# A change to a kernel

A Trainium2 kernel in Tile for eight cores. Each change is traced through the code before it is run; then its result is given, and at the end why.

## The inputs

From the reference program:

~~~python
kernel_name = 'mk_seq_preln_d1_jaxref_r4_1f2186'
~~~

The reference program's inputs, by name, type and shape, before any split over the cores:

~~~text
L0_attn_x: bfloat16 [1, 4096, 512]
L0_attn_A_log: bfloat16 [512, 16]
L0_attn_D: bfloat16 [512]
L0_attn_x_proj_w: bfloat16 [160, 512]
L0_attn_dt_proj_w: bfloat16 [512, 128]
L0_attn_dt_proj_b: bfloat16 [512]
L0_ffn_router_logits: bfloat16 [512, 8]
L0_ffn_gating_einsum: bfloat16 [8, 2, 512, 512]
L0_ffn_linear: bfloat16 [8, 512, 512]
L0_ffn_per_expert_scale: bfloat16 [8]
L0_ffn_router_scale: bfloat16 [512]
~~~

## The kernel

This version passes the check below. Lines that stand in the diff are not repeated here, as marked.

~~~python
import concourse.tile as tile
import concourse.bass as bass
from concourse import mybir
# ... lines 4 to 15 stand in the diff
        "L0_ffn_gating_einsum": (MESH, None, None, None),
    }
def kernel(tc, ins, outs):
    nc = tc.nc
# ... lines 20 to 300 stand in the diff
~~~

## The check

Each version is built for the chip and then run in the instruction-level simulator with its race detector on. The run must end, and the outputs must be finite and agree with the reference within bounds. A version can fail by a data race, a semaphore race, a deadlock, NaN or inf, wrong values, a read of memory that it has not written, or a refusal by the build. The simulator fills memory that was never written with NaN and refuses most reads of bytes that still belong to an earlier tile. Tile gives a tile its slot at its first write; tiles of one tag take their slots in the order in which the code first writes them, while other ready work may be reordered; a deadlock over slots is found when the kernel is built.

## Change 1, to the kernel above

~~~diff
--- before.py
+++ after.py
@@ -4,12 +4,15 @@
 from concourse.kernels.custom_comms.mesh import tile_mesh_allgather_device, tile_mesh_alltoall_device
 F32 = mybir.dt.float32
 BF = mybir.dt.bfloat16
-I32 = mybir.dt.int32
 OP = mybir.AluOpType
 AF = mybir.ActivationFunctionType
 AX = mybir.AxisListType
+ET = mybir.EngineType
 G = [list(range(8))]
 MESH = ("core_a", "core_b", "hbm")
+CH = [128, 128, 128, 128]
+NC = len(CH)
+BASE = [8 * sum(CH[:c]) for c in range(NC)]
 def input_shard_spec():
     return {
         "L0_attn_A_log": (MESH, None),
@@ -20,281 +23,443 @@
     x = ins["L0_attn_x"]
     out = outs[0]
     pid = nc.sync.partition_id()
-    with tc.sbuf_pool(name="w", bufs=1) as W, tc.sbuf_pool(name="per", bufs=1) as S:
-        pro_cm = tc.sbuf_pool(name="pro", bufs=1)
-        P = pro_cm.__enter__()
-        nhalf = S.tile([128, 1], F32, name="nhalf")
+    dld = [nc.dram_tensor(f"dld{c}", [64, 8, n], F32) for c, n in enumerate(CH)]
+    bcd = [nc.dram_tensor(f"bcd{c}", [32, 8, n], F32) for c, n in enumerate(CH)]
+    ogd = [nc.dram_tensor(f"ogd{c}", [n, 8, 512], BF) for c, n in enumerate(CH)]
+    with tc.sbuf_pool(name="w", bufs=1) as W, tc.sbuf_pool(name="sc", bufs=2) as A:
+        early_cm = tc.sbuf_pool(name="early", bufs=1)
+        E = early_cm.__enter__()
+        xb = W.tile([128, NC, 512], BF, name="xb")
+        wx = E.tile([128, 512], BF, name="wx")
+        wbc = E.tile([32, 512], BF, name="wbc")
+        wdt = E.tile([128, 4, 128], BF, name="wdt")
+        brow = W.tile([1, 8, 2, 64], BF, name="brow")
+        gl = E.tile([128, 8, 512], BF, name="gl")
+        dbc = W.tile([128, 512], BF, name="dbc")
+        alog = E.tile([8, 128], BF, name="alog")
+        rw = E.tile([128, 4, 8], BF, name="rw")
+        rs = E.tile([4, 128], BF, name="rs")
+        pes = W.tile([128, 8], BF, name="pes")
+        def ldx(c):
+            n = CH[c]
+            nc.sync.dma_start(out=xb[0:n, c, :], in_=x[0, bass.ds(pid * n + BASE[c], n), :])
+        nc.scalar.dma_start(out=wx[:], in_=ins["L0_attn_x_proj_w"][0:128, :])
+        nc.scalar.dma_start(out=wdt[:], in_=ins["L0_attn_dt_proj_w"].rearrange("(a p) r -> p a r", p=128))
+        ldx(0)
+        nc.sync.dma_start(out=wbc[:], in_=ins["L0_attn_x_proj_w"][128:160, :])
+        for k in range(2):
+            nc.sync.dma_start(out=brow[:, :, k, :], in_=ins["L0_attn_dt_proj_b"].rearrange("(o s d) -> o s d", o=1, s=8))
+        nc.sync.dma_start(out=gl[:], in_=ins["L0_ffn_gating_einsum"][0].rearrange("g (a p) f -> p (g a) f", p=128))
+        nc.sync.dma_start(out=alog[:], in_=ins["L0_attn_A_log"].rearrange("(j d) n -> j (d n)", j=8))
+        nc.sync.dma_start(out=dbc[:], in_=ins["L0_attn_D"][:].partition_broadcast(128))
+        for c in range(1, NC):
+            ldx(c)
+        nc.sync.dma_start(out=rw[:], in_=ins["L0_ffn_router_logits"].rearrange("(a p) e -> p a e", p=128))
+        nc.sync.dma_start(out=rs[:], in_=ins["L0_ffn_router_scale"].rearrange("(a p) -> a p", p=128))
+        nc.sync.dma_start(out=pes[:], in_=ins["L0_ffn_per_expert_scale"][:].partition_broadcast(128))
+        nhalf = W.tile([128, 1], F32, name="nhalf")
+        idb = W.tile([128, 128], BF, name="idb")
+        idf = W.tile([128, 128], F32, name="idf")
+        seld = W.tile([128, 8, 128], BF, name="seld")
+        idd = W.tile([128, 2, 128], BF, name="idd")
+        sel32 = W.tile([128, 4, 32], F32, name="sel32")
+        ones = W.tile([1, 128], BF, name="ones")
         nc.vector.memset(nhalf[:], -0.5)
-        def rsqrt(o, i, eps):
-            nc.vector.tensor_scalar(o, i, eps, None, OP.add)
-            nc.gpsimd.tensor_tensor(o, o, nhalf[:], OP.pow)
-        xb = P.tile([128, 4, 512], BF, name="xb")
-        for q in range(4):
-            nc.sync.dma_start(out=xb[:, q, :], in_=x[0, bass.ds(pid * 128 + q * 1024, 128), :])
-        wx = P.tile([128, 512], BF, name="wx")
-        wbc = P.tile([64, 512], BF, name="wbc")
-        wdt = P.tile([128, 4, 128], BF, name="wdt")
-        nc.scalar.dma_start(out=wx[:], in_=ins["L0_attn_x_proj_w"][0:128, :])
-        nc.scalar.dma_start(out=wbc[0:32, :], in_=ins["L0_attn_x_proj_w"][128:160, :])
-        nc.scalar.dma_start(out=wbc[32:64, :], in_=ins["L0_attn_x_proj_w"][128:160, :])
-        nc.scalar.dma_start(out=wdt[:], in_=ins["L0_attn_dt_proj_w"].rearrange("(a p) r -> p a r", p=128))
-        alog = P.tile([8, 128], BF, name="alog")
-        nc.scalar.dma_start(out=alog[:], in_=ins["L0_attn_A_log"].rearrange("(j d) n -> j (d n)", j=8))
-        bt = P.tile([8, 2, 64], BF, name="bt")
-        for k in range(2):
-            nc.scalar.dma_start(out=bt[:, k, :], in_=ins["L0_attn_dt_proj_b"].rearrange("(s d) -> s d", s=8))
-        gl = P.tile([128, 8, 512], BF, name="gl")
-        nc.sync.dma_start(out=gl[:], in_=ins["L0_ffn_gating_einsum"][0].rearrange("g (a p) f -> p (g a) f", p=128))
-        rw = P.tile([128, 4, 8], BF, name="rw")
-        nc.scalar.dma_start(out=rw[:], in_=ins["L0_ffn_router_logits"].rearrange("(a p) e -> p a e", p=128))
-        rs = P.tile([4, 128], BF, name="rs")
-        nc.scalar.dma_start(out=rs[:], in_=ins["L0_ffn_router_scale"].rearrange("(a p) -> a p", p=128))
-        dbc = P.tile([128, 512], BF, name="dbc")
-        nc.scalar.dma_start(out=dbc[:], in_=ins["L0_attn_D"][:].partition_broadcast(128))
-        pes = S.tile([128, 8], BF, name="pes")
-        nc.scalar.dma_start(out=pes[:], in_=ins["L0_ffn_per_expert_scale"][:].partition_broadcast(128))
-        lin = W.tile([128, 8, 4, 512], BF, name="lin")
-        for e in range(8):
-            nc.sync.dma_start(out=lin[:, e], in_=ins["L0_ffn_linear"][e].rearrange("(a p) f -> p a f", p=128))
-        idb = S.tile([128, 128], BF, name="idb")
-        idf = S.tile([128, 128], F32, name="idf")
-        seld = S.tile([128, 8, 128], BF, name="seld")
-        selb = S.tile([64, 2, 128], BF, name="selb")
-        idd = P.tile([128, 2, 128], BF, name="idd")
-        sel8 = S.tile([128, 8], F32, name="sel8")
-        if True:
-            C = P
-            it = C.tile([128, 128], F32, name="it")
-            t1 = C.tile([128, 1024], BF, name="t1")
-            kw = dict(allow_small_or_imprecise_dtypes=True)
-            nc.gpsimd.iota(it[:, 0:128], pattern=[[-1, 128]], base=0, channel_multiplier=1, **kw)
-            nc.vector.tensor_scalar(idf[:], it[:, 0:128], 0.0, None, OP.is_equal)
-            nc.vector.tensor_copy(idb[:], idf[:])
-            it2 = C.tile([128, 2, 2, 64], F32, name="it2")
-            nc.gpsimd.iota(it2[:], pattern=[[-64, 2], [0, 2], [-1, 64]], base=0, channel_multiplier=1, **kw)
-            nc.vector.tensor_scalar(idd[:], it2[:].rearrange("p a b c -> p a (b c)"), 0.0, None, OP.is_equal)
-            it3 = C.tile([128, 8, 8, 16], BF, name="it3")
+        nc.vector.memset(ones[:], 1.0)
+        kw = dict(allow_small_or_imprecise_dtypes=True)
+        it = E.tile([128, 128], F32, name="it")
+        nc.gpsimd.iota(it[:], pattern=[[-1, 128]], base=0, channel_multiplier=1, **kw)
+        nc.vector.tensor_scalar(idf[:], it[:], 0.0, None, OP.is_equal)
+        nc.vector.tensor_copy(idb[:], idf[:])
+        it2 = E.tile([128, 2, 2, 64], F32, name="it2")
+        nc.gpsimd.iota(it2[:], pattern=[[-64, 2], [0, 2], [-1, 64]], base=0, channel_multiplier=1, **kw)
+        nc.vector.tensor_scalar(idd[:], it2[:].rearrange("p a b c -> p a (b c)"), 0.0, None, OP.is_equal)
+        def consts():
+            t1 = E.tile([128, 1024], BF, name="t1")
+            it3 = E.tile([128, 8, 8, 16], BF, name="it3")
             nc.gpsimd.iota(it3[:], pattern=[[-8, 8], [-1, 8], [0, 16]], base=0, channel_multiplier=1, **kw)
             i3 = it3[:].rearrange("p a b c -> p (a b c)")
-            sd = seld[:].rearrange("p a b -> p (a b)")
             nc.vector.tensor_scalar(t1[:], i3, 0.0, None, OP.is_equal)
-            nc.vector.scalar_tensor_tensor(sd, i3, 64.0, t1[:], OP.is_equal, OP.add)
-            it4 = C.tile([64, 2, 8, 16], F32, name="it4")
-            nc.gpsimd.iota(it4[:], pattern=[[-16, 2], [0, 8], [-1, 16]], base=0, channel_multiplier=1, **kw)
-            i4 = it4[:].rearrange("p a b c -> p (a b c)")
-            nc.vector.tensor_scalar(t1[0:64, 0:256], i4, 0.0, None, OP.is_equal)
-            nc.vector.scalar_tensor_tensor(selb[:].rearrange("p a b -> p (a b)"), i4, 32.0, t1[0:64, 0:256], OP.is_equal, OP.add)
-            it5 = C.tile([128, 8], F32, name="it5")
-            nc.gpsimd.iota(it5[:], pattern=[[-16, 8]], base=0, channel_multiplier=1, **kw)
-            nc.vector.tensor_scalar(t1[:, 0:8], it5[:], 0.0, None, OP.is_ge)
-            nc.vector.scalar_tensor_tensor(sel8[:], it5[:], 15.0, t1[:, 0:8], OP.is_le, OP.mult)
-        wxT = P.tile([128, 4, 128], BF, name="wxT")
-        wbcT = P.tile([128, 4, 64], BF, name="wbcT")
-        wdtT = P.tile([128, 8, 2, 64], BF, name="wdtT")
-        asc = S.tile([128, 8], F32, name="asc")
-        bias = P.tile([128, 8], F32, name="bias")
-        rwf = S.tile([128, 4, 8], F32, name="rwf")
+            nc.vector.scalar_tensor_tensor(seld[:].rearrange("p a b -> p (a b)"), i3, 64.0, t1[:], OP.is_equal, OP.add)
+            it5 = E.tile([128, 4, 32], F32, name="it5")
+            t2 = E.tile([128, 128], F32, name="t2")
+            nc.gpsimd.iota(it5[:], pattern=[[128, 4], [-16, 32]], base=0, channel_multiplier=1, **kw)
+            i5 = it5[:].rearrange("p a b -> p (a b)")
+            nc.vector.tensor_scalar(t2[:], i5, 0.0, None, OP.is_ge)
+            nc.vector.scalar_tensor_tensor(sel32[:].rearrange("p a b -> p (a b)"), i5, 15.0, t2[:], OP.is_le, OP.mult)
+        wxT = W.tile([128, 4, 128], BF, name="wxT")
+        wbcT = W.tile([128, 4, 32], BF, name="wbcT")
+        wdtT = W.tile([128, 8, 2, 64], BF, name="wdtT")
+        asc = W.tile([128, 8], F32, name="asc")
+        rwf = W.tile([128, 4, 8], F32, name="rwf")
         wg = W.tile([128, 8, 4, 1024], BF, name="wg")
-        xd = S.tile([128, 4, 512], F32, name="xd")
-        recd = S.tile([128, 8, 512], BF, name="recd")
-        recu = S.tile([128, 8, 512], BF, name="recu")
-        recb = S.tile([64, 8, 512], BF, name="recb")
-        with tc.psum_pool(name="pps", bufs=1) as PP:
-            uh = P.tile([128, 4, 512], BF, name="uh")
-            ul = P.tile([128, 4, 512], BF, name="ul")
-            for q in range(4):
-                st = P.tile([128, 6], F32, name="st", bufs=4)
-                mv = P.tile([128, 2], F32, name="mv", bufs=4)
-                rstd = P.tile([128, 1], F32, name="rstd", bufs=4)
-                nc.vector.bn_stats(st[:], xb[:, q, :])
-                nc.vector.bn_aggr(mv[:], st[:])
-                rsqrt(rstd[:], mv[:, 1:2], 1e-5)
-                u = P.tile([128, 512], F32, name="u", bufs=2)
-                nc.vector.tensor_scalar(u[:], xb[:, q, :], mv[:, 0:1], rstd[:], OP.subtract, OP.mult)
-                nc.scalar.copy(uh[:, q, :], u[:])
-                nc.vector.tensor_sub(ul[:, q, :], u[:], uh[:, q, :])
-                nc.gpsimd.tensor_mul(xd[:, q, :], u[:], dbc[:])
-                nc.gpsimd.tensor_add(xd[:, q, :], xd[:, q, :], xb[:, q, :])
-            tp = PP.tile([128, 4, 128], BF, name="tp", bufs=2)
-            for a in range(4):
-                nc.tensor.transpose(tp[:, a, :], wx[:, a * 128:(a + 1) * 128], idb[:])
-            nc.scalar.copy(wxT[:], tp[:])
-            tp = PP.tile([128, 4, 128], BF, name="tp", bufs=2)
-            for a in range(4):
-                nc.tensor.transpose(tp[:, a, 0:64], wbc[:, a * 128:(a + 1) * 128], idb[0:64, 0:64])
-            nc.scalar.copy(wbcT[:], tp[:, :, 0:64])
-            tp = PP.tile([128, 4, 128], BF, name="tp", bufs=2)
-            for a in range(4):
-                nc.tensor.transpose(tp[:, a, :], wdt[:, a, :], idb[:])
-            for k in range(2):
-                nc.scalar.copy(wdtT[:, :, k, :], tp[:].rearrange("p a (s d) -> p (a s) d", s=2))
-            sm = PP.tile([128, 128], BF, name="sm")
-            nc.tensor.transpose(sm[:, 0:8], alog[:], idb[0:8, 0:8])
-            nc.tensor.transpose(sm[:, 16:24], bt[:].rearrange("p a b -> p (a b)"), idb[0:8, 0:8])
-            nc.tensor.transpose(sm[:, 32:36], rs[:], idb[0:4, 0:4])
-            nc.scalar.activation(asc[:], sm[:, 0:8], AF.Exp)
-            nc.vector.tensor_scalar(asc[:], asc[:], -1.0, None, OP.mult)
-            nc.vector.tensor_copy(bias[:], sm[:, 16:24])
-            rsT = P.tile([128, 4], F32, name="rsT")
-            nc.vector.tensor_scalar(rsT[:], sm[:, 32:36], float(512.0 ** -0.5), None, OP.mult)
-            for a in range(4):
-                nc.vector.tensor_scalar(rwf[:, a, :], rw[:, a, :], rsT[:, a:a + 1], None, OP.mult)
-            uT = P.tile([128, 4, 2, 512], BF, name="uT")
-            for a in range(4):
-                tpu = PP.tile([128, 2, 512], BF, name="tpu", bufs=2)
+        hlast = W.tile([128, 8], F32, name="hlast")
+        with tc.psum_pool(name="qps", bufs=1) as Q:
+            def bank(tag, shape, dt=F32):
+                return Q.tile(shape, dt, name=tag, bufs=2)
+            xds, recus, BCs = {}, {}, {}
+            def prologue(c):
+                n = CH[c]
+                st = A.tile([128, 6], F32, name="st")
+                mv = A.tile([128, 2], F32, name="mv")
+                rstd = A.tile([128, 1], F32, name="rstd")
+                xc = xb[0:n, c, :]
+                nc.vector.bn_stats(st[0:n], xc)
+                nc.vector.bn_aggr(mv[0:n], st[0:n])
+                nc.vector.tensor_scalar(rstd[0:n], mv[0:n, 1:2], 1e-5, None, OP.add)
+                nc.gpsimd.tensor_tensor(rstd[0:n], rstd[0:n], nhalf[0:n], OP.pow)
+                yield
+                u = A.tile([128, 512], F32, name="u", bufs=1)
+                uh = A.tile([128, 512], BF, name="uh", bufs=1)
+                ul = A.tile([128, 512], BF, name="ul", bufs=1)
+                nc.vector.tensor_scalar(u[0:n], xc, mv[0:n, 0:1], rstd[0:n], OP.subtract, OP.mult)
+                nc.scalar.copy(uh[0:n], u[0:n])
+                nc.vector.tensor_sub(ul[0:n], u[0:n], uh[0:n])
+                yield
+                uT = A.tile([128, 4, 2, n], BF, name="uT", bufs=1)
                 for k, src in enumerate((uh, ul)):
-                    for q in range(4):
-                        nc.tensor.transpose(tpu[:, k, q * 128:(q + 1) * 128], src[:, q, a * 128:(a + 1) * 128], idb[:])
-                nc.vector.tensor_copy(uT[:, a], tpu[:])
-            ps_r = PP.tile([128, 512], F32, name="psa", bufs=2)
-            ps_b = PP.tile([128, 512], F32, name="psa", bufs=2)
-            for a in range(4):
+                    tp = bank("gp", [128, 4, n], BF)
+                    for a in range(4):
+                        nc.tensor.transpose(tp[:, a, :], src[0:n, a * 128:(a + 1) * 128], idb[0:n, 0:n])
+                    if k:
+                        nc.vector.tensor_copy(uT[:, :, k, :], tp[:])
+                    else:
+                        nc.scalar.copy(uT[:, :, k, :], tp[:])
+                yield
+                ps_r = bank("up", [128, n])
+                ps_b = bank("up", [32, n])
+                for dst, w in ((ps_r, wxT), (ps_b, wbcT)):
+                    for k in range(2):
+                        for a in range(4):
+                            nc.tensor.matmul(dst[:], w[:, a, :], uT[:, a, k, :], start=(a + k == 0), stop=(a + k == 4))
+                drh = A.tile([128, n], BF, name="drh", bufs=1)
+                drl = A.tile([128, n], BF, name="drl", bufs=1)
+                nc.scalar.copy(drh[:], ps_r[:])
+                nc.vector.tensor_sub(drl[:], ps_r[:], drh[:])
+                paybc = A.tile([32, n], F32, name="paybc", bufs=1)
+                nc.scalar.copy(paybc[:], ps_b[:])
+                yield
+                sp = A.tile([128, 8, n], F32, name="sp", bufs=1)
+                payu = A.tile([128, 8, n], BF, name="payu", bufs=1)
+                for hf in range(2):
+                    ps = bank("gp", [128, 4, n])
+                    for i in range(4):
+                        s = 4 * hf + i
+                        nc.tensor.matmul(ps[:, i, :], brow[:, s].rearrange("p a b -> p (a b)"), ones[:, 0:n], start=True, stop=False)
+                        lw = wdtT[:, s].rearrange("p a b -> p (a b)")
+                        nc.tensor.matmul(ps[:, i, :], lw, drh[:], start=False, stop=False)
+                        nc.tensor.matmul(ps[:, i, :], lw, drl[:], start=False, stop=True)
+                    nc.scalar.activation(sp[:, 4 * hf:4 * hf + 4, :], ps[:], AF.Softplus)
+                for hf in range(2):
+                    pu = bank("up", [128, 4, n])
+                    for i in range(4):
+                        s = 4 * hf + i
+                        for k in range(2):
+                            nc.tensor.matmul(pu[:, i, :], idd[:, s % 2, :], uT[:, s // 2, k, :], start=(k == 0), stop=(k == 1))
+                    sl = slice(4 * hf, 4 * hf + 4)
+                    nc.vector.tensor_mul(payu[0:64, sl, :], sp[0:64, sl, :], pu[0:64])
+                    nc.vector.tensor_mul(sp[64:128, sl, :], sp[64:128, sl, :], pu[64:128])
+                tile_mesh_alltoall_device(tc, dld[c][:], sp[0:64], replica_groups=G)
+                yield
+                nc.scalar.copy(payu[64:128], sp[64:128])
+                nc.vector.tensor_sub(payu[64:128], sp[64:128], payu[64:128])
+                recu = A.tile([128, 8, n], BF, name="recu")
+                tile_mesh_allgather_device(tc, bcd[c][:], paybc[:], "R p f -> S p R f", replica_groups=G)
+                tile_mesh_alltoall_device(tc, recu[:], payu[:], replica_groups=G)
+                recus[c] = recu
+                yield
+                xd = A.tile([128, 512], F32, name="xd")
+                nc.gpsimd.tensor_mul(xd[0:n], u[0:n], dbc[0:n])
+                nc.gpsimd.tensor_add(xd[0:n], xd[0:n], xc)
+                xds[c] = xd
+                yield
+            def ldbc(c):
+                T = 8 * CH[c]
+                r = []
                 for k in range(2):
-                    nc.tensor.matmul(ps_r[:], wxT[:, a, :], uT[:, a, k, :], start=(a + k == 0), stop=(a + k == 4))
-            for a in range(4):
+                    t = A.tile([128, T], F32, name="Bq" if k == 0 else "Cq")
+                    nc.sync.dma_start(out=t[:], in_=bcd[c][16 * k:16 * k + 16].rearrange("p r t -> p (r t)").unsqueeze(0).broadcast_to([8, 16, T]))
+                    r.append(t)
+                BCs[c] = r
+            def wprep():
+                tp = bank("gp", [128, 4, 128], BF)
+                for a in range(4):
+                    nc.tensor.transpose(tp[:, a, :], wx[:, a * 128:(a + 1) * 128], idb[:])
+                nc.scalar.copy(wxT[:], tp[:])
+                tp = bank("gp", [128, 4, 128], BF)
+                for a in range(4):
+                    nc.tensor.transpose(tp[:, a, :], wdt[:, a, :], idb[:])
                 for k in range(2):
-                    nc.tensor.matmul(ps_b[0:64, :], wbcT[:, a, :], uT[:, a, k, :], start=(a + k == 0), stop=(a + k == 4))
-            drh = P.tile([128, 512], BF, name="drh")
-            drl = P.tile([128, 512], BF, name="drl")
-            nc.scalar.copy(drh[:], ps_r[:])
-            nc.vector.tensor_sub(drl[:], ps_r[:], drh[:])
-            paybc = P.tile([64, 512], BF, name="paybc")
-            nc.scalar.copy(paybc[:], ps_b[0:64, :])
-            nc.vector.tensor_sub(paybc[32:64, :], ps_b[32:64, :], paybc[32:64, :])
-            payd = P.tile([128, 8, 512], BF, name="payd", tag="pay", bufs=2)
-            payu = P.tile([128, 8, 512], BF, name="payu", tag="pay", bufs=2)
-            for s in range(8):
-                delta = P.tile([128, 512], F32, name="delta", bufs=2)
-                duf = P.tile([128, 512], F32, name="duf", bufs=2)
-                ps = PP.tile([128, 512], F32, name="psa", bufs=2)
-                lw = wdtT[:, s].rearrange("p a b -> p (a b)")
-                nc.tensor.matmul(ps[:], lw, drh[:], start=True, stop=False)
-                nc.tensor.matmul(ps[:], lw, drl[:], start=False, stop=True)
-                nc.scalar.activation(delta[:], ps[:], AF.Softplus, bias=bias[:, s:s + 1])
-                nc.scalar.copy(payd[:, s, :], delta[:])
-                nc.gpsimd.tensor_sub(payd[64:128, s, :], delta[64:128, :], payd[64:128, s, :])
-                pu = PP.tile([128, 512], F32, name="pu", bufs=1)
-                for k in range(2):
-                    nc.tensor.matmul(pu[:], idd[:, s % 2, :], uT[:, s // 2, k, :], start=(k == 0), stop=(k == 1))
-                nc.vector.tensor_mul(duf[:], delta[:], pu[:])
-                nc.vector.tensor_copy(payu[:, s, :], duf[:])
-                nc.vector.tensor_sub(payu[64:128, s, :], duf[64:128, :], payu[64:128, s, :])
-            tile_mesh_alltoall_device(tc, recd[:], payd[:], replica_groups=G)
-            tile_mesh_alltoall_device(tc, recu[:], payu[:], replica_groups=G)
-            tile_mesh_allgather_device(tc, recb[:], paybc[:], "R p f -> S p R f", replica_groups=G)
-            wgT = P.tile([128, 4, 1024], BF, name="wgT", tag="pay", bufs=2)
-            for a in range(4):
-                tpu = PP.tile([128, 2, 512], BF, name="tpu", bufs=2)
+                    nc.vector.tensor_copy(wdtT[:, :, k, :], tp[:].rearrange("p a (s d) -> p (a s) d", s=2))
+                tp = bank("up", [128, 4, 32], BF)
+                for a in range(4):
+                    nc.tensor.transpose(tp[:, a, :], wbc[:, a * 128:(a + 1) * 128], idb[0:32, 0:32])
+                nc.scalar.copy(wbcT[:], tp[:])
+            def wprep2():
+                sm = bank("up", [128, 64], BF)
+                nc.tensor.transpose(sm[:, 0:8], alog[:], idb[0:8, 0:8])
+                nc.tensor.transpose(sm[:, 32:36], rs[:], idb[0:4, 0:4])
+                nc.scalar.activation(asc[:], sm[:, 0:8], AF.Exp)
+                nc.vector.tensor_scalar(asc[:], asc[:], -1.0, None, OP.mult)
+                rsT = E.tile([128, 4], F32, name="rsT")
+                nc.vector.tensor_scalar(rsT[:], sm[:, 32:36], float(512.0 ** -0.5), None, OP.mult)
+                for a in range(4):
+                    nc.vector.tensor_scalar(rwf[:, a, :], rw[:, a, :], rsT[:, a:a + 1], None, OP.mult)
+            wgT = E.tile([128, 4, 1024], BF, name="wgT")
+            def wgate(a):
+                tpu = Q.tile([128, 2, 512], BF, name="du")
                 for m in range(8):
                     nc.tensor.transpose(tpu[:, m // 4, (m % 4) * 128:(m % 4 + 1) * 128], gl[:, m, a * 128:(a + 1) * 128], idb[:])
                 nc.vector.tensor_copy(wgT[:, a, :], tpu[:].rearrange("p a b -> p (a b)"))
-            tile_mesh_allgather_device(tc, wg[:].rearrange("p r a h -> p r (a h)"), wgT[:].rearrange("p a h -> p (a h)"),
-                                       "R p f -> S p R f", replica_groups=G)
-        pro_cm.__exit__(None, None, None)
-        with tc.sbuf_pool(name="sc", bufs=2) as A, tc.psum_pool(name="qps", bufs=1) as Q:
-            hlast = S.tile([128, 8], F32, name="hlast")
-            yrs = {}
-            def scan(q):
-                Bq = A.tile([128, 1024], F32, name="Bq", bufs=1)
-                Cq = A.tile([128, 1024], F32, name="Cq", bufs=1)
-                for k, dst in enumerate((Bq, Cq)):
-                    for g in range(2):
-                        ps = Q.tile([128, 512], F32, name="dl", bufs=2)
-                        nc.tensor.matmul(ps[:], selb[:, k, :], recb[:, 4 * g:4 * g + 4, q * 128:(q + 1) * 128], start=True, stop=True)
-                        nc.scalar.copy(dst[:, g * 512:(g + 1) * 512], ps[:])
-                yps = Q.tile([128, 8, 64], F32, name="yps", bufs=1)
-                for j in range(8):
-                    dA = A.tile([128, 1024], F32, name="dA")
-                    du = Q.tile([128, 1024], F32, name="du", bufs=1)
-                    for g in range(2):
-                        ps = Q.tile([128, 512], F32, name="dl", bufs=2)
-                        nc.tensor.matmul(ps[:], seld[:, j, :], recd[:, 4 * g:4 * g + 4, q * 128:(q + 1) * 128], start=True, stop=True)
-                        nc.scalar.activation(dA[:, g * 512:(g + 1) * 512], ps[:], AF.Exp, scale=asc[:, j:j + 1])
-                        nc.tensor.matmul(du[:, g * 512:(g + 1) * 512], seld[:, j, :], recu[:, 4 * g:4 * g + 4, q * 128:(q + 1) * 128], start=True, stop=True)
-                    dbu = A.tile([128, 1024], F32, name="dbu")
-                    nc.vector.tensor_mul(dbu[:], du[:], Bq[:])
-                    h = A.tile([128, 1024], F32, name="h")
-                    nc.vector.tensor_tensor_scan(h[:], dA[:], dbu[:], 0.0 if q == 0 else hlast[:, j:j + 1], OP.mult, OP.add)
-                    nc.gpsimd.tensor_copy(hlast[:, j:j + 1], h[:, 1023:1024])
-                    nc.gpsimd.tensor_mul(h[:], h[:], Cq[:])
-                    for b in range(8):
-                        nc.tensor.matmul(yps[:, b, j * 8:(j + 1) * 8], h[:, b * 128:(b + 1) * 128], sel8[:], start=True, stop=True, skip_group_check=True)
-                ysb = A.tile([128, 8, 64], F32, name="ysb", bufs=1)
-                nc.scalar.copy(ysb[:], yps[:])
-                yr = A.tile([128, 8, 64], F32, name="yr")
-                tile_mesh_alltoall_device(tc, yr[:], ysb[:], replica_groups=G)
-                yrs[q] = yr
-            def moe(q):
-                yr = yrs[q]
+                tile_mesh_allgather_device(tc, wg[:, :, a, :], wgT[:, a, :], "R p f -> S p R f", replica_groups=G, stream="w")
+            steps = [(c, j) for c in range(NC) for j in range(8)]
+            X, Y, DU, yps, yrs = {}, {}, {}, {}, {}
+            def ld(s):
+                if s >= len(steps):
+                    return
+                c, j = steps[s]
+                T = 8 * CH[c]
+                if j == 0:
+                    ldbc(c)
+                X[s] = A.tile([128, T], F32, name="X", bufs=5)
+                nc.sync.dma_start(out=X[s][:], in_=dld[c][8 * j:8 * j + 8].rearrange("p r t -> p (r t)").unsqueeze(1).broadcast_to([8, 16, T]))
+            def duB(s):
+                if s >= len(steps):
+                    return
+                c, j = steps[s]
+                n = CH[c]
+                DU[s] = Q.tile([128, 8 * n], F32, name="du")
+                for g in range(2):
+                    nc.tensor.matmul(DU[s][:, g * 4 * n:(g + 1) * 4 * n], seld[:, j, :], recus[c][:, 4 * g:4 * g + 4, :], start=True, stop=True)
+            def ex(s):
+                if s >= len(steps):
+                    return
+                c, j = steps[s]
+                nc.scalar.activation(X[s][:], X[s][:], AF.Exp, scale=asc[:, j:j + 1])
+            def db(s):
+                if s >= len(steps):
+                    return
+                c, j = steps[s]
+                Y[s] = A.tile([128, 8 * CH[c]], F32, name="Y", bufs=3)
+                nc.vector.tensor_mul(Y[s][:], DU[s][:], BCs[c][0][:])
+            def sc(s):
+                c, j = steps[s]
+                T = 8 * CH[c]
+                nc.vector.tensor_tensor_scan(Y[s][:], X[s][:], Y[s][:], 0.0 if c == 0 else hlast[:, j:j + 1], OP.mult, OP.add)
+                if c < NC - 1:
+                    nc.scalar.copy(hlast[:, j:j + 1], Y[s][:, T - 1:T])
+            def pm(s):
+                c, j = steps[s]
+                nc.gpsimd.tensor_mul(X[s][:], Y[s][:], BCs[c][1][:])
+            def ns(s):
+                if s < 0:
+                    return
+                c, j = steps[s]
+                n = CH[c]
+                if j == 0:
+                    yps[c] = Q.tile([128, 2, 2 * n], F32, name="y")
+                for g in range(4):
+                    nc.tensor.matmul(yps[c][32 * g:32 * g + 32, j // 4, :], sel32[:, j % 4, :], X[s][:, g * 2 * n:(g + 1) * 2 * n],
+                                     start=(j % 4 == 0), stop=(j % 4 == 3), tile_position=(0, 32 * g), skip_group_check=True)
+            M = {}
+            def post(c):
+                n = CH[c]
+                ysb = A.tile([128, 2, 2 * n], F32, name="ysb", bufs=1)
+                nc.scalar.copy(ysb[:], yps[c][:])
+                yT = bank("gp", [128, 2, 2, 128])
+                for jh in range(2):
+                    for tb in range(2):
+                        nc.tensor.transpose(yT[0:n, jh, tb, :], ysb[:, jh, tb * n:(tb + 1) * n], idf[:])
+                yt = A.tile([128, 8, 64], F32, name="yt", bufs=1)
+                for jh in range(2):
+                    nc.scalar.copy(yt[0:n, :, jh * 32:(jh + 1) * 32].rearrange("p (g t) c -> p t g c", t=2),
+                                   yT[0:n, jh].rearrange("p t (g c) -> p t g c", g=4))
+                yr = A.tile([128, 8, 64], F32, name="yr", bufs=1)
+                tile_mesh_alltoall_device(tc, yr[0:n], yt[0:n], replica_groups=G)
+                yield
+                yield
                 x1 = A.tile([128, 512], F32, name="x1")
-                nc.vector.tensor_add(x1[:], yr[:].rearrange("p a b -> p (a b)"), xd[:, q, :])
                 st = A.tile([128, 6], F32, name="st")
                 mv = A.tile([128, 2], F32, name="mv")
                 rstd = A.tile([128, 1], F32, name="rstd")
                 r2 = A.tile([128, 1], F32, name="r2")
-                nc.vector.bn_stats(st[:], x1[:])
-                nc.vector.bn_aggr(mv[:], st[:])
-                rsqrt(rstd[:], mv[:, 1:2], 1e-5)
-                nc.vector.tensor_mul(r2[:], mv[:, 1:2], rstd[:])
-                nc.vector.tensor_mul(r2[:], r2[:], rstd[:])
-                rsqrt(r2[:], r2[:], 1e-6)
-                u2 = A.tile([128, 512], F32, name="u2", bufs=1)
-                nc.vector.tensor_scalar(u2[:], x1[:], mv[:, 0:1], rstd[:], OP.subtract, OP.mult)
-                tps = Q.tile([128, 4, 128], F32, name="mp", bufs=3)
-                for a in range(4):
-                    nc.tensor.transpose(tps[:, a, :], u2[:, a * 128:(a + 1) * 128], idf[:])
-                u2T = A.tile([128, 4, 128], F32, name="u2T", bufs=1)
-                u2b = A.tile([128, 4, 128], BF, name="u2b")
+                nc.vector.tensor_add(x1[0:n], yr[0:n].rearrange("p a b -> p (a b)"), xds[c][0:n])
+                nc.vector.bn_stats(st[0:n], x1[0:n])
+                nc.vector.bn_aggr(mv[0:n], st[0:n])
+                nc.vector.tensor_scalar(rstd[0:n], mv[0:n, 1:2], 1e-5, None, OP.add)
+                nc.gpsimd.tensor_tensor(rstd[0:n], rstd[0:n], nhalf[0:n], OP.pow)
+                yield
+                u2 = A.tile([128, 512], F32, name="u", bufs=1)
+                nc.vector.tensor_scalar(u2[0:n], x1[0:n], mv[0:n, 0:1], rstd[0:n], OP.subtract, OP.mult)
+                nc.vector.tensor_mul(r2[0:n], mv[0:n, 1:2], rstd[0:n])
+                nc.vector.tensor_mul(r2[0:n], r2[0:n], rstd[0:n])
+                nc.vector.tensor_scalar(r2[0:n], r2[0:n], 1e-6, None, OP.add)
+                nc.gpsimd.tensor_tensor(r2[0:n], r2[0:n], nhalf[0:n], OP.pow)
+                tps = bank("gp", [128, 4, n])
+                for a in range(4):
+                    nc.tensor.transpose(tps[:, a, :], u2[0:n, a * 128:(a + 1) * 128], idf[0:n, 0:n])
+                u2T = A.tile([128, 4, n], F32, name="u2T", bufs=1)
+                u2b = A.tile([128, 4, n], BF, name="u2b")
                 nc.scalar.copy(u2T[:], tps[:])
-                nc.vector.tensor_copy(u2b[:], u2T[:])
-                lps = Q.tile([128, 8], F32, name="mp", bufs=3)
-                for a in range(4):
-                    nc.tensor.matmul(lps[:], u2T[:, a, :], rwf[:, a, :], start=(a == 0), stop=(a == 3))
+                nc.scalar.copy(u2b[:], tps[:])
+                yield
+                lps = bank("up", [128, 8])
+                for a in range(4):
+                    nc.tensor.matmul(lps[0:n], u2T[:, a, :], rwf[:, a, :], start=(a == 0), stop=(a == 3))
                 lg = A.tile([128, 16], F32, name="lg")
                 mx = A.tile([128, 8], F32, name="mx")
                 nm = A.tile([128, 1], F32, name="nm")
                 rep = A.tile([128, 16], F32, name="rep")
-                ex = A.tile([128, 8], F32, name="ex")
+                exx = A.tile([128, 8], F32, name="exx")
                 wt = A.tile([128, 8], F32, name="wt")
                 sm = A.tile([128, 1], F32, name="sm")
-                nc.vector.memset(lg[:, 8:16], -3e38)
-                nc.vector.tensor_scalar(lg[:, 0:8], lps[:], r2[:], None, OP.mult)
-                nc.vector.max(mx[:], lg[:, 0:8])
-                nc.vector.tensor_scalar(nm[:], mx[:, 0:1], -1.0, None, OP.mult)
-                nc.vector.memset(mx[:, 2:8], -3e38)
-                nc.vector.match_replace(rep[:], mx[:], lg[:], 3e38)
-                nc.scalar.activation(ex[:], lg[:, 0:8], AF.Exp, bias=nm[:])
-                nc.vector.tensor_tensor(wt[:], rep[:, 0:8], lg[:, 0:8], OP.not_equal)
-                nc.vector.tensor_mul(wt[:], wt[:], ex[:])
-                nc.vector.reduce_sum(sm[:], wt[:], axis=AX.X)
-                nc.vector.reciprocal(sm[:], sm[:])
-                nc.vector.scalar_tensor_tensor(wt[:], wt[:], sm[:], pes[:], OP.mult, OP.mult)
-                for e in range(8):
-                    gp = Q.tile([128, 4, 128], F32, name="mp", bufs=3)
-                    up = Q.tile([128, 4, 128], F32, name="mp", bufs=3)
-                    for k, dst in enumerate((gp, up)):
-                        for m in range(4):
-                            for a in range(4):
-                                c = k * 512 + m * 128
-                                nc.tensor.matmul(dst[:, m, :], wg[:, e, a, c:c + 128], u2b[:, a, :], start=(a == 0), stop=(a == 3))
-                    ge = A.tile([128, 512], BF, name="ge")
-                    ac = A.tile([128, 4, 128], BF, name="ac")
-                    nc.scalar.activation(ge[:], gp[:].rearrange("p a b -> p (a b)"), AF.Gelu_apprx_tanh)
-                    nc.vector.tensor_mul(ac[:].rearrange("p a b -> p (a b)"), up[:].rearrange("p a b -> p (a b)"), ge[:])
-                    op = Q.tile([128, 512], F32, name="mp", bufs=3)
-                    for m in range(4):
-                        nc.tensor.matmul(op[:], ac[:, m, :], lin[:, e, m, :], start=(m == 0), stop=(m == 3))
-                    nc.vector.scalar_tensor_tensor(x1[:], op[:], wt[:, e:e + 1], x1[:], OP.mult, OP.add)
-                ob = A.tile([128, 512], BF, name="ob")
-                nc.vector.tensor_copy(ob[:], x1[:])
-                og = A.tile([128, 8, 512], BF, name="og", bufs=1)
-                tile_mesh_allgather_device(tc, og[:], ob[:], "R p f -> S p R f", replica_groups=G)
-                nc.sync.dma_start(out=out[0, q * 1024:(q + 1) * 1024, :].rearrange("(r p) f -> p r f", p=128), in_=og[:])
-            scan(0)
-            scan(1)
-            moe(0)
-            scan(2)
-            moe(1)
-            scan(3)
-            moe(2)
-            moe(3)
+                nc.vector.memset(lg[0:n, 8:16], -3e38)
+                nc.vector.tensor_scalar(lg[0:n, 0:8], lps[0:n], r2[0:n], None, OP.mult)
+                nc.vector.max(mx[0:n], lg[0:n, 0:8])
+                nc.vector.tensor_scalar(nm[0:n], mx[0:n, 0:1], -1.0, None, OP.mult)
+                nc.vector.memset(mx[0:n, 2:8], -3e38)
+                nc.vector.match_replace(rep[0:n], mx[0:n], lg[0:n], 3e38)
+                nc.scalar.activation(exx[0:n], lg[0:n, 0:8], AF.Exp, bias=nm[0:n])
+                nc.vector.tensor_tensor(wt[0:n], rep[0:n, 0:8], lg[0:n, 0:8], OP.not_equal)
+                nc.vector.tensor_mul(wt[0:n], wt[0:n], exx[0:n])
+                nc.vector.reduce_sum(sm[0:n], wt[0:n], axis=AX.X)
+                nc.vector.reciprocal(sm[0:n], sm[0:n])
+                nc.vector.scalar_tensor_tensor(wt[0:n], wt[0:n], sm[0:n], pes[0:n], OP.mult, OP.mult)
+                wtp = bank("up", [8, n])
+                nc.tensor.transpose(wtp[:], wt[0:n], idf[0:n, 0:n])
+                wT = A.tile([8, n], BF, name="wT", bufs=1)
+                nc.vector.tensor_copy(wT[:], wtp[:])
+                wb = A.tile([128, 8, n], BF, name="wb")
+                for hf in range(2):
+                    wbp = bank("up", [128, 4, n])
+                    for i in range(4):
+                        e = 4 * hf + i
+                        nc.tensor.matmul(wbp[:, i, :], idb[0:8, e:e + 1].broadcast_to([8, 128]), wT[:], start=True, stop=True)
+                    nc.scalar.copy(wb[:, 4 * hf:4 * hf + 4, :], wbp[:])
+                M[c] = dict(x1=x1, u2b=u2b, wb=wb)
+                experts.extend((c, e) for e in range(8))
+                yield
+            experts, GU, ACT_ = [], {}, {}
+            def uw(k):
+                c, e = k
+                m = M[c]
+                n = CH[c]
+                t = A.tile([128, 4, n], BF, name="u2w", bufs=3)
+                nc.gpsimd.tensor_mul(t[:], m["u2b"][:], m["wb"][:, e:e + 1, :].broadcast_to([128, 4, n]))
+                m[e] = t
+            def gu(k):
+                c, e = k
+                m = M[c]
+                n = CH[c]
+                gp = bank("gp", [128, 4, n])
+                up = bank("up", [128, 4, n])
+                for kk, (dst, src) in enumerate(((gp, m["u2b"]), (up, m[e]))):
+                    for h in range(4):
+                        for a in range(4):
+                            o = kk * 512 + h * 128
+                            nc.tensor.matmul(dst[:, h, :], wg[:, e, a, o:o + 128], src[:, a, :], start=(a == 0), stop=(a == 3))
+                GU[k] = (gp, up)
+            def act(k):
+                c, e = k
+                n = CH[c]
+                gp, up = GU.pop(k)
+                ge = A.tile([128, 4, n], BF, name="ge")
+                ub = A.tile([128, 4, n], BF, name="ub")
+                nc.scalar.activation(ge[:], gp[:], AF.Gelu_apprx_tanh)
+                nc.scalar.copy(ub[:], up[:])
+                ACT_[k] = (ge, ub)
+            def mul(k):
+                c, e = k
+                n = CH[c]
+                ge, ub = ACT_.pop(k)
+                ac = A.tile([128, 4, n], BF, name="ac")
+                nc.vector.tensor_mul(ac[:], ub[:], ge[:])
+                ACT_[k] = ac
+            def dn(k):
+                c, e = k
+                n = CH[c]
+                ac = ACT_.pop(k)
+                if e == 0:
+                    M[c]["acc"] = Q.tile([128, 512], F32, name="acc")
+                acc = M[c]["acc"]
+                for h in range(4):
+                    nc.tensor.matmul(acc[0:n], ac[:, h, :], lin[:, e, h, :], start=(e == 0 and h == 0), stop=(e == 7 and h == 3), skip_group_check=True)
+                if e == 7:
+                    ob = A.tile([128, 512], BF, name="ob", bufs=1)
+                    nc.vector.tensor_add(ob[0:n], acc[0:n], M[c]["x1"][0:n])
+                    tile_mesh_allgather_device(tc, ogd[c][:], ob[0:n], "R p f -> S p R f", replica_groups=G)
+                    nc.sync.dma_start(out=out[0, BASE[c]:BASE[c] + 8 * n, :].rearrange("(r p) f -> p r f", p=n), in_=ogd[c][:])
+            p0 = prologue(0)
+            next(p0)
+            next(p0)
+            wprep()
+            for _ in p0:
+                pass
+            consts()
+            wprep2()
+            for a in range(4):
+                wgate(a)
+            early_cm.__exit__(None, None, None)
+            lin_cm = tc.sbuf_pool(name="lin", bufs=1, reuse_waits="tile")
+            L = lin_cm.__enter__()
+            lin = L.tile([128, 8, 4, 512], BF, name="lin")
+            for s in range(3):
+                ld(s)
+            for e in range(8):
+                nc.scalar.dma_start(out=lin[:, e], in_=ins["L0_ffn_linear"][e].rearrange("(a p) f -> p a f", p=128))
+            man = tc.manual_schedule(engines={ET.PE, ET.Activation, ET.DVE, ET.Pool, ET.SP})
+            man.__enter__()
+            tasks = []
+            def run_tasks():
+                for t in list(tasks):
+                    if next(t, "end") == "end":
+                        tasks.remove(t)
+            ex(0)
+            duB(0)
+            db(0)
+            NS = len(steps)
+            pend, cur, s = [], [], 0
+            while True:
+                scanning = s < NS
+                if not scanning and not (tasks or experts or cur or pend):
+                    break
+                even = s % 2 == 0
+                if scanning:
+                    ld(s + 3)
+                if even:
+                    pend, cur = cur, experts[:2]
+                    del experts[:2]
+                    if scanning:
+                        ex(s + 1)
+                        ex(s + 2)
+                    for k in pend:
+                        mul(k)
+                    if pend:
+                        dn(pend[0])
+                    for k in cur:
+                        uw(k)
+                if not even and len(cur) > 1:
+                    gu(cur[1])
+                if not even and len(pend) > 1:
+                    dn(pend[1])
+                if scanning:
+                    duB(s + 1)
+                    ns(s - 1)
+                    sc(s)
+                    pm(s)
+                    db(s + 1)
+                elif s == NS:
+                    ns(s - 1)
+                if even and cur:
+                    gu(cur[0])
+                if not even:
+                    for k in cur:
+                        act(k)
+                if s % 8 == 0 and 8 <= s <= NS:
+                    tasks.append(post(s // 8 - 1))
+                if s % 8 == 0 and s // 8 + 1 < NC and scanning:
+                    tasks.append(prologue(s // 8 + 1))
+                run_tasks()
+                s += 1
+            man.__exit__(None, None, None)
+            lin_cm.__exit__(None, None, None)
~~~

### Trace

1. Hunks in order.
 - Header: drops `I32`; adds `ET`, `CH = [128]*4`, `NC = 4`, `BASE = [0, 1024, 2048, 3072]`.
 - DRAM staging: `dld[c]` [64,8,128], `bcd[c]` [32,8,128], `ogd[c]` [128,8,512].
 - Pools: `w`, `sc` (bufs 2), `early`, later `lin`; PSUM pool `qps` with tags gp, up (2 each), du, y, acc.
 - Loads and constants: `brow`, `ones`, `sel32`, `seld`, `idd`.
 - `prologue(c)` is a generator with seven yields; `post(c)` is another.
 - Scan helpers: `ld`, `ldbc`, `duB`, `ex`, `db`, `sc`, `pm`, `ns`.
 - Expert helpers: `uw`, `gu`, `act`, `mul`, `dn`.
 - Driver: a manual schedule over five engines, with a loop that steps `s` from 0 to beyond 32.

2. PSUM space. gp is [128,4,128] F32, 2 KiB, so two slots take 2 banks, and up takes 2. du is [128,1024] F32, two banks. y is [128,2,256] F32, one bank, and acc is one. The total is 8 of 8. Each `duB` matmul writes 512 columns, one bank. It fits exactly.

3. SBUF space, in bytes per partition.
 - `w`: wg 65536, xb 4096, brow, seld and wdtT 2048 each, dbc and wxT 1024 each, idf, idd and sel32 512 each, idb, ones and wbcT 256 each, rwf 128, asc and hlast 32 each, pes 16, nhalf 4. Sum 80340.
 - `sc`: u 2048, uh and ul 2048, uT 2048, drh and drl 512, paybc 512, sp 4096, payu 2048, recu 4096, xd 4096, Bq and Cq 16384, X 20480, Y 12288, ysb, yt and yr 6144, x1 4096, u2T 2048, u2b 2048, wT 256, wb 4096, u2w 3072, ge, ub and ac 6144, ob 1024. That is 99584, plus 544 of small tiles, so 100128.
 - `lin`: 32768; `early` is smaller and closed earlier.
 - Total 213236. The Trainium skill's SBUF page gives about 208 KiB usable after the descriptor scratch, 212992 if taken exactly. The overshoot is 244 bytes against a figure stated as approximate. The earlier version, summed the same way, stands near 211.3 thousand and passes. A refusal for space is a real possibility, but not certain from printed lines.

4. Operand rules. `nc.gpsimd.tensor_mul` in `uw`, `pm` and the `xd` lines reads SBUF only, so GpSimd never touches PSUM. `db` reads `DU` in PSUM and `BCs` in SBUF, one PSUM input, which VectorE permits. `dn` adds `acc` in PSUM to `x1` in SBUF, also one. BF transposes go into BF PSUM tiles, F32 into F32. These close.

5. Accumulation flags. In `bank("gp")` of `prologue`, four column ranges in one bank each open with `start=True` and close before the next opens, so no group is interrupted. In `ns`, for g = 0..3 the output is partitions 32g to 32g+31, a separate quadrant per g; `start` at j=0 clears only that quadrant's bits. At j=4 the start clears the bits of the first half, which is finished at j=3 and whose data stays. `acc` is a single group. These hold.

6. Scan arithmetic. `sel32[p, j, col]` is 1 where 0 <= p + 128j - 16col <= 15, so col = 8j + p//16. `yps[32g:..., j//4, :]` then collects channel columns for j%4. `seld[p, j, m]` has p = 8j + m//16 or that plus 64, matching the high and low halves of `payu`. The broadcast in `ld` of `[8,16,T]` gives 16 copies of each of 8 rows, the same layout. Consistent.

7. X has 5 slots. At trip s, `ld(s+3)` writes tile s+3, whose slot was tile s-2. Its last reader is `ns(s-2)`, issued in trip s-1, before. Y has 3 slots: `db(s+1)` reuses tile s-2, last read by `pm(s-2)`. No cycle appears. `du` with one slot: `duB(s+1)` follows `db(s)` of the previous trip. That ordering is acyclic.

8. Who writes `dld[c]` and `bcd[c]` before `ld` reads them? Chunk 0: `for _ in p0: pass` exhausts the generator before `ld(0)`, so both are written. Chunk 1 must be counted. `tasks.append(prologue(s // 8 + 1))` at s=0 adds prologue(1), and `run_tasks()` at the end of each trip advances it one segment:
 - s=0: statistics, first yield.
 - s=1: u, uh, ul.
 - s=2: uT.
 - s=3: ps_r, ps_b, drh, paybc.
 - s=4: sp and `tile_mesh_alltoall_device(tc, dld[c][:], sp[0:64], ...)`.
 - s=5: `tile_mesh_allgather_device(tc, bcd[c][:], paybc[:], ...)` and recu.
 - s=6: xd.

9. The reader. `ld(s + 3)` stands at the head of the trip. At s=5 it is `ld(8)`, and `steps[8]` = (1, 0). Because j == 0, it calls `ldbc(1)`, which issues `nc.sync.dma_start(out=t[:], in_=bcd[c][16 * k:16 * k + 16]...)` for Bq and Cq. The `dld[1]` read is fine, being written at s=4. But `bcd[1]` is written only by segment six, in `run_tasks()` at the end of that same trip s=5. Is there another writer of `bcd[1]`? The only line naming `bcd` as a destination is that allgather. So the read precedes its write in program order.

10. Can the dependency tracker repair it? It orders accesses as traced: the read at s=5 comes first, so the later gather becomes a write after a read and waits for it. So no reordering lifts the gather ahead. The same happens for chunk 2 (ld at s=13, gather at the end of s=13) and chunk 3 (s=21). It is not a one-off edge.

11. Consequence. `bcd[1]` is plain scratch DRAM, never written before, so the load takes unwritten memory into Bq and Cq. If the load were let through, `db(8)`, at s=7, would multiply Bq into Y, and the scan would carry the unwritten values onward. The local read has no earlier write on any order of the code.

12. Remaining places. `recus[1]` is set at s=5, and `duB(8)` runs at s=7: in time. `xds[1]` is set at s=6, used by `post(1)` after s=16. `lin` is loaded before the experts start. The bodies of the mesh collectives are not printed.

13. Weighing. The certain fault is `ldbc(c)` reading `bcd[c]` one half trip before its only writer, for c = 1, 2, 3. The space overshoot of 244 bytes would come first if the limit is exactly 208 KiB, but that figure is approximate. The forecast is a read of never-written memory, with refusal for space next and NaN as the alternative label.

Verdict before the run: it reads memory that it has not written, or goes out of bounds (chance of passing: 9 in 100).

### Result

The version was refused by the build.

~~~text
ValueError: Not enough space for pool "lin" with 32 kb per partition, max_allocated=0 in MemoryType.SB. There was 31.28125 kb per partition left
Pool allocated at kernel.py:446
~~~

## Trying a fix

Step 3 found it: pool "lin" asks 32 KiB, 31.28125 remain, 736 bytes short. One "wb" slot returns 2048; its last uw precedes the next write. Step 9's late bcd gather and the shared "u" slot, held from trip 9 to 14 against u2 at 11, are mended too.

~~~diff
--- before.py
+++ after.py
@@ -126,4 +126,8 @@
                     else:
                         nc.scalar.copy(uT[:, :, k, :], tp[:])
+                xd = A.tile([128, 512], F32, name="xd")
+                nc.gpsimd.tensor_mul(xd[0:n], u[0:n], dbc[0:n])
+                nc.gpsimd.tensor_add(xd[0:n], xd[0:n], xc)
+                xds[c] = xd
                 yield
                 ps_r = bank("up", [128, n])
@@ -161,16 +165,11 @@
                     nc.vector.tensor_mul(sp[64:128, sl, :], sp[64:128, sl, :], pu[64:128])
                 tile_mesh_alltoall_device(tc, dld[c][:], sp[0:64], replica_groups=G)
+                tile_mesh_allgather_device(tc, bcd[c][:], paybc[:], "R p f -> S p R f", replica_groups=G)
                 yield
                 nc.scalar.copy(payu[64:128], sp[64:128])
                 nc.vector.tensor_sub(payu[64:128], sp[64:128], payu[64:128])
                 recu = A.tile([128, 8, n], BF, name="recu")
-                tile_mesh_allgather_device(tc, bcd[c][:], paybc[:], "R p f -> S p R f", replica_groups=G)
                 tile_mesh_alltoall_device(tc, recu[:], payu[:], replica_groups=G)
                 recus[c] = recu
-                yield
-                xd = A.tile([128, 512], F32, name="xd")
-                nc.gpsimd.tensor_mul(xd[0:n], u[0:n], dbc[0:n])
-                nc.gpsimd.tensor_add(xd[0:n], xd[0:n], xc)
-                xds[c] = xd
                 yield
             def ldbc(c):
@@ -330,5 +329,5 @@
                 wT = A.tile([8, n], BF, name="wT", bufs=1)
                 nc.vector.tensor_copy(wT[:], wtp[:])
-                wb = A.tile([128, 8, n], BF, name="wb")
+                wb = A.tile([128, 8, n], BF, name="wb", bufs=1)
                 for hf in range(2):
                     wbp = bank("up", [128, 4, n])
~~~

After the saving 34080 bytes remain for the 32768 of "lin". The wb write at s=20 follows uw of experts 6 and 7. The gather ends in trip 4, before ldbc at 5. The xd lines, now in trip 10, follow the x1 read that frees their slot and release u before trip 11. The unprinted mesh collectives and slot choice in the two-slot gp and up tags remain the risk. Chance of passing: 66 in 100.

The patched version passed the check.

The run confirms that the patched version builds and passes the check in the simulator; it was not run on a chip. The patch cures the refusal and gives up the second `wb` slot, so one chunk's write waits for the last chunk's `uw`. The gather and `xd` moves were not tested alone, so neither second fault is proven. One tag for `yt` and `u2T`, both 2048 bytes, is another possible place for the saving, but it was not run.

## Why change 1 failed

SBUF pools open together must fit in what the Trainium skill's SBUF page puts at about 208 KiB per partition. Here they are `w`, `sc` and `lin`; `early` is closed before `lin` opens. Each slot counts, rounded up to 32 bytes, so a second slot of a tag costs its full size. Before the change, the tiles summed the same way stayed below that limit.

On a chip. The build refuses this version, so no program exists and nothing reaches a chip.

The trace in hindsight. Step 3 reached the cause but stopped short. Its sums for `w`, `sc` and `lin` recount correctly, though the earlier version summed the same way gives 210964, and 211.3 thousand only with slots rounded up. It called the limit approximate and left the 244-byte overshoot open. Rounding slots to 32 bytes widens it to 576; a further 160 bytes of the shortfall are not explained by printed lines. Small tiles such as `nm`, `sm` and `rstd` are where rounding costs. Step 13 then ranked a run-time fault above a refusal that precedes any run.

Steps 8 to 11 hold in the printed order, but that fault was not run by itself. The patched version lacks it, because the gather of `bcd[1]` is issued at s=4, before `ldbc(1)` at s=5.

Step 7 checked slot reuse for X, Y and `du` only. It missed tag "u" with `bufs=1`: `post(0)` writes `u2` at s=11 while `prologue(2)`'s `u`, written at s=9, is still to be read by the `xd` lines at s=14. On GpSimd those lines stand behind `pm(12)`, which needs `sc(12)`, and VectorE issues `sc(12)` after the `u2` write. That closes a cycle and is likely a deadlock under the fixed engine order; not run. In the patched version the `xd` lines read `u` at s=10.

To carry over. When a change adds tiles and opens a large pool late, sum every slot of the pools open at once, rounded up to 32 bytes. If even the unrounded total passes 208 KiB, forecast a refusal before any run-time fault.
